# A change to a kernel

A Trainium2 kernel in raw Bass. Each change is traced through the code before it is run; then its result is given, and at the end why.

## The inputs

The reference program's inputs, by name, type and shape:

~~~text
x: float32 [4, 1024, 256]
ctx_768: float32 [4, 77, 192]
mask_BxS2_bk0: bool [4, 77]
L0_xattn_ln_x_g: float32 [192]
L0_xattn_ln_x_b: float32 [192]
L0_xattn_ln_l_g: float32 [256]
L0_xattn_ln_l_b: float32 [256]
L0_xattn_qn_g: float32 [64]
L0_xattn_kn_g: float32 [64]
L0_xattn_Wq: float32 [256, 256]
L0_xattn_Wkv: float32 [512, 192]
L0_xattn_Wlkv: float32 [512, 256]
L0_xattn_Wo: float32 [256, 256]
L0_xattn_bo: float32 [256]
L0_ffn_gate_w: float32 [64, 256]
L0_ffn_gate_bias: float32 [64]
L0_ffn_w_gate: float32 [64, 256, 128]
L0_ffn_w_up: float32 [64, 256, 128]
L0_ffn_w_down: float32 [64, 128, 256]
~~~

## The kernel

This version passes the check below. Parts that the changes do not touch are left out, as marked.

~~~python
from contextlib import ExitStack
import numpy as np
import concourse.bass as bass
from concourse import mybir
F32 = mybir.dt.float32
F32R = mybir.dt.float32r
BF16 = mybir.dt.bfloat16
U32 = mybir.dt.uint32
I32 = mybir.dt.int32
U8 = mybir.dt.uint8
ALU = mybir.AluOpType
ACT = mybir.ActivationFunctionType
AX = mybir.AxisListType
P = 128
B, S, D = 4, 1024, 256
NCTX, DCTX = 77, 192
H, DH = 4, 64
PR = H // 2
TPB = S // P
QT = 4
QW = QT * P
NKT = TPB + 1
NCP = NCTX + 1
NK = S + NCP
VW = DH + 1
VP = 3 * DH
NSC = 3
E, TOPK, G, TG, CAP = 64, 8, 8, 4, 256
EG = E // G
I = 128
ROUTE_SCALE = 2.5
NTOK = B * S
DUMP = CAP
ROW = D + 1 + E
LN_EPS = 1e-5
RMS_EPS = 1e-8
BIG = 1e30
MAGIC = 0x5F3759DF
SIDE = 3
RING = 8
JOIN_PARTS = 8
W_FREE = (16, 22, 39)
W_BUFS = W_FREE[-1]
NPR = 3
KEY_PAIRS = (NKT + 1) // 2
def key_order(b):
    return (0, 1, 2, 3, 4, 5, 6, 7, TPB) if b == 0 else (4, 5, 6, 7, 0, 1, 2, 3, TPB)
COST = {"z": {"act": 0.6}, "ln_turn": {"pe": 0.25, "act": 0.95}, "qk": {"pe": 1.75, "act": 1.2},
        "v": {"pe": 0.9, "act": 0.4, "dve": 0.7}, "rs": {"dve": 0.7}, "norm": {"pool": 1.8}, "norm_q": {"pool": 1.5},
        "hi": {"act": 1.7}, "lo": {"pool": 1.3}, "ql": {"pool": 1.8}, "q_turn": {"pe": 0.45, "act": 0.6},
        "k_turn": {"pe": 0.45, "act": 0.6}, "kv_done": {}, "stats": {"dve": 0.9}, "x_next": {},
        "max": {"pe": 0.45, "dve": 1.4}, "max_ctx": {"pe": 0.6, "dve": 0.5}, "neg": {"dve": 0.4},
        "qb": {"pe": 0.9, "act": 1.2}, "residual": {"pool": 3.2}, "proj": {"pe": 0.9, "dve": 1.1}, "store": {},
        "hn_scale": {"dve": 0.7}, "hn": {"act": 0.6}, "hn_turn": {"pe": 0.25, "act": 0.4},
        "logits": {"pe": 0.45, "act": 0.25}, "gates": {"dve": 0.9}, "group_sums": {"dve": 2.2}, "groups": {"dve": 0.9},
        "group_ids": {"dve": 0.9}, "mask_groups": {"dve": 1.2}, "bar_groups": {"dve": 0.9}, "best": {"dve": 0.9},
        "replace": {"dve": 1.2}, "chosen": {"dve": 0.8}, "count": {"dve": 0.8}, "pos": {"pe": 0.6, "dve": 0.9},
        "slots": {"dve": 1.5}, "slot_ids": {"dve": 0.4}, "weights": {"dve": 1.2}, "scale_weights": {"dve": 1.0},
        "scat": {"pool": 1.2}, "scale": {"dve": 1.3}, "lag": {}}
SCORES, VALUES, COPIES = {"pe": 0.95, "act": 1.2}, {"pe": 1.75}, {"act": 2.4}
SLOT = 2.4
STATS_PIECES = 9
CHOICE = ("gates", "group_sums", "groups", "group_ids", "mask_groups", "bar_groups", "best", "replace", "chosen",
          "count", "pos", "slots", "slot_ids", "weights", "scale_weights")
FILLS = 4
HALF_SCATTERS = 16 * QT * TOPK
PHASE = 2 * NKT * PR
KEY_PACE = 4
ROOM = 1
START = -60
HALVES = ((0, QT // 2), (QT // 2, QT))
LAST = (B - 1, 1, PR - 1)
def passes_of(blk):
    return HALVES if blk == LAST else ((0, QT),)
class Plan:
    def __init__(self):
        self.tasks, self.units, self.steps, self.blocks, self.passes = [], [], [], [], []
        self.slots, self.load, self.at, self.newest, self.routed = {}, {}, {}, {}, []
        order = [(b, x, pr) for b in range(B) for x in range(2) for pr in range(PR)]
        n_slots = PHASE * 2 * B
        last = n_slots - 2 * NKT
        for g in range(n_slots):
            if g < last:
                self.fill(g, SCORES if g % 2 == 0 else VALUES)
            else:
                self.fill(g, {e: (SCORES.get(e, 0.0) + VALUES.get(e, 0.0)) / 2 for e in ("pe", "act")})
            if g % (2 * NKT) == 2 * NKT - 1:
                self.fill(g, COPIES)
        steps = [(*blk, kt, *part) for blk in order for part in passes_of(blk) for kt in range(NKT)]
        value_slot = [2 * n + 1 if 2 * n + 1 < last else last + n - last // 2 for n in range(len(steps))]
        self.keys(0, START, START, 3)
        self.maxima((0, 0, 0), START, -3)
        for n, blk in enumerate(order[:-1]):
            self.scales(blk, 2 * NKT * (n + 1), 0, QT)
        for n, part in enumerate(HALVES):
            self.scales(LAST, last + NKT * (n + 1), *part)
        self.put(("residual", 0, 0), 0)
        for b in range(B):
            a = 2 * PHASE * b
            for n, blk in enumerate([(b, 0, 1), (b, 1, 0), (b, 1, 1)]):
                self.maxima(blk, a + 2 * NKT * n, a + 2 * NKT * (n + 1) - 4)
            if b + 1 < B:
                self.stats(b + 1, a - 10 if b else a)
                self.keys(b + 1, a, a + PHASE, KEY_PACE)
                self.maxima((b + 1, 0, 0), a + PHASE + 2 * NKT, a + 2 * PHASE - 4)
            for x in range(2):
                if (b, x) != (0, 0):
                    self.route((b, 0) if x else (b - 1, 1), a + PHASE * x + 4)
        for n, part in enumerate(HALVES):
            self.route((B - 1, 1), last + NKT * (n + 1), *part)
        for g in range(START, 0):
            for t in self.slots.get(g, ()):
                self.add(*t)
        self.add("scores", *steps[0])
        n = 0
        for g in range(n_slots):
            if (g % 2 == 0 or g >= last) and n + 1 < len(steps):
                self.add("scores", *steps[n + 1])
            done = value_slot[n] == g
            if done:
                self.add("values", *steps[n])
                n += 1
            for t in self.slots.get(g, ()):
                self.add(*t)
            if done and steps[n - 1][3] == NKT - 1:
                self.add("o_copy", *steps[n - 1][:3], *steps[n - 1][4:])
        for g in sorted(self.slots):
            if g >= n_slots:
                for t in self.slots[g]:
                    self.add(*t)
    def fill(self, g, cost):
        for e, c in cost.items():
            at = g
            while c > 0:
                have = self.load.get((e, at), 0.0)
                part = min(c, max(SLOT - have, 0.0))
                self.load[(e, at)] = have + part
                c -= part
                at += 1
    def put(self, t, first, after=(), room=ROOM):
        first = max([first, self.newest.get(t[0], first)] + [self.at[k] + hop for k, hop in after])
        cost = COST[t[0]]
        def over(g):
            return max([0.0] + [self.load.get((e, g), 0.0) + c - SLOT for e, c in cost.items()])
        g = min(range(first, first + room + 1), key=over)
        self.slots.setdefault(g, []).append(t)
        for e, c in cost.items():
            self.load[(e, g)] = self.load.get((e, g), 0.0) + c
        self.at[t] = self.newest[t[0]] = g
        return g
    def chain(self, tasks, first, after=(), pace=0):
        for n, t in enumerate(tasks):
            self.put(t, first + int(pace * n), after)
            after = [(t, 0 if n + 1 < len(tasks) and set(COST[tasks[n + 1][0]]) == set(COST[t[0]]) else 1)]
        return after
    def scales(self, blk, first, q0, q1):
        self.chain([("scale", *blk, q) for q in range(q0, q1)], first + 1, pace=1)
    def stats(self, b, first):
        self.put(("x_next", b), first, [(("z", b - 1, TPB), 1)])
        self.chain([("stats", b, n) for n in range(STATS_PIECES)], first, [(("x_next", b), 4)])
    def keys(self, b, first, free, pace):
        begin = max(first, self.at[("stats", b, STATS_PIECES - 1)] + 1 if b else first)
        for pair in range(KEY_PAIRS):
            tiles = key_order(b)[2 * pair:2 * pair + 2]
            for j in tiles:
                n = key_order(b).index(j)
                self.put(("z", b, j), begin + int(pace * n), [(("v", b, key_order(b)[n - 2]), 1)] if n >= 2 else [])
                self.put(("ln_turn", b, j), first, [(("z", b, j), 1)])
                read = [(("lo", b, pair - 2), 1), (("ql", b, pair - 2), 1)] if pair >= 2 else []
                self.put(("qk", b, j), first, [(("ln_turn", b, j), 1)] + read)
                self.put(("v", b, j), first, [(("qk", b, j), 1)])
            after = self.chain([("rs", b, pair, n) for n in range(4)], first, [(("v", b, tiles[-1]), 1)])
            after = self.chain([("norm", b, pair)] + ([("norm_q", b, pair)] if pair < KEY_PAIRS - 1 else []), first, after)
            turned = [(("k_turn", b, key_order(b)[2 * pair - 1]), 1), (("ql", b, pair - 1), 1)] if pair else []
            self.put(("hi", b, pair), first, after + turned)
            self.put(("lo", b, pair), first, [(("hi", b, pair), 1)])
            if pair < KEY_PAIRS - 1:
                late = free if tiles[0] < QT else first
                self.put(("ql", b, pair), late, [(("lo", b, pair), 0)])
                for j in tiles:
                    self.put(("q_turn", b, j), late, [(("hi", b, pair), 1)])
            for j in tiles:
                self.put(("k_turn", b, j), first, [(("lo", b, pair), 1)])
        self.put(("kv_done", b), first, [(("k_turn", b, TPB), 1), (("ql", b, KEY_PAIRS - 2), 0)])
    def maxima(self, blk, first, due):
        b, x, pr = blk
        halves = (0, 1) if b == 0 else (1, 0)
        tasks = [("max", b, x, pr, t, half) for half in halves for t in range(QT)]
        tasks += [("max_ctx", b, x, 2 * pr), ("max_ctx", b, x, 2 * pr + 1)]
        if first > 0:
            first = max(first, self.at[("kv_done", b)] + 1)
        pace = max(due - 3 - first, 0) / len(tasks)
        after = [(("neg", *self.last_blk), 1)] if first > 0 else []
        for n, t in enumerate(tasks):
            made = [(("k_turn", b, QT * t[5] + QT - 1 if t[0] == "max" else TPB), 1), (("q_turn", b, QT * x + QT - 1), 1)]
            self.put(t, first + int(pace * n), after + made, 1)
        self.put(("neg", *blk), first, [(tasks[-1], 1), (tasks[-3], 1)], 0)
        self.put(("qb", *blk), first, [(("neg", *blk), 1), (("ql", b, KEY_PAIRS - 2), 1)], 0)
        self.last_blk = blk
    def route(self, half, first, t0=0, t1=QT):
        b, x = half
        parts = [(t, t + 1) for t in range(t0, t1)] if t0 else [(t0, t1)]
        after = self.chain(self.route_tasks(b, x, t0, t1), first, [(("scale", b, x, PR - 1, t1 - 1), 1)])
        for part in parts:
            tasks = [(kind, b, x, *part) for kind in CHOICE]
            self.routed = self.chain(tasks, first, after + self.routed)
            for q in range(*part):
                for k in range(TOPK):
                    n = (q - part[0]) * TOPK + k
                    wait = n // 2 if (b, x) >= (B - 2, 1) else n
                    self.put(("scat", b, x, q, k), self.at[tasks[-1]] + 1 + wait, self.routed, 2)
    def add(self, kind, *args):
        if kind in ("ln_turn", "qk", "v", "q_turn", "k_turn", "max_ctx", "proj", "hn_turn", "logits", "pos"):
            self.units.append((kind, *args))
        if kind in ("max", "qb"):
            self.units += [(kind, *args, i) for i in range(2)]
        if kind == "scores":
            self.steps.append(args)
            if args[3] == 0:
                self.passes.append(args[:3] + args[4:])
                if args[4] == 0:
                    self.blocks.append(args[:3])
        self.tasks.append((kind, *args))
    def route_tasks(self, b, x, t0, t1):
        tiles = range(t0, t1)
        out = [("proj", b, x, t) for t in tiles]
        if t1 == QT:
            out.append(("store", b, x))
        out += [("hn_scale", b, x, n, t0, t1) for n in range(4)]
        out += [("hn", b, x, t) for t in tiles]
        if (b, x) != (B - 1, 1):
            out.append(("residual", b, 1) if x == 0 else ("residual", b + 1, 0))
        for t in tiles:
            out.append(("hn_turn", b, x, t))
            if t > t0:
                out.append(("logits", b, x, t - 1))
        return out + [("logits", b, x, t1 - 1)]
def build(nc, a, out):
    with ExitStack() as ctx:
        def sem(name):
            return ctx.enter_context(nc.semaphore(name))
        slot_rows = nc.dram_tensor("slot_rows", [E * CAP, ROW], F32).ap()
        odd_sum = nc.dram_tensor("odd_sum", [NTOK + DUMP, D], F32).ap()
        names = ["x_loaded", "ctx_loaded", "wqkv_in", "wkvx_in", "qk_g_in", "misc_in", "mask_loaded", "mask_made",
                 "const_made", "empty_made", "pads_made", "filled", "vec_step", "pool_step", "stats_done", "z_made", "unit_full",
                 "emptied_act", "emptied_vec", "squares_summed", "rs_made", "normed", "hi_made", "lo_made", "ql_made",
                 "kb_copied0", "kb_copied1", "neg_made", "scores_full", "probs_made", "values_done",
                 "o_copied", "o_scaled", "xres_loaded", "xres_based", "x2_stored", "hn_scaled", "hn_made", "sel_made",
                 "slots_made", "rows_made", "scattered0", "scattered1",
                 *[f"w_early{n}" for n in range(3)], *[f"w_loaded{n}" for n in range(W_BUFS)],
# ... lines 251 to 253 left out
def rsqrt(v, link, x, shifted, y, t, pieces=range(4)):
    if 0 in pieces:
        link(v.tensor_scalar(shifted, x.bitcast(U32), 1, None, ALU.logical_shift_right))
        link(v.tensor_scalar(y.bitcast(I32), shifted, -1.0, float(MAGIC), ALU.mult, ALU.add))
    for n in pieces:
        if n > 0:
            link(v.scalar_tensor_tensor(t, y, -0.5, y, ALU.mult, ALU.mult))
            link(v.tensor_tensor(t, t, x, ALU.mult))
            link(v.scalar_tensor_tensor(y, t, 1.5, y, ALU.add, ALU.mult))
def layernorm_stats(v, link, s, m, b, piece):
    eps_v, scale, scale2, half, shifted = (m[n] for n in ("st_v", "ln_s", "st_r", "st_t", "st_i"))
    mean, var = m["mv"][:, :, 0], m["mv"][:, :, 1]
    lat = slice(0, TPB)
# ... lines 267 to 275 left out
    elif piece == 3:
        for j in range(NKT):
            rj = P if j < TPB else NCTX
            i = v.bn_aggr(m["mv"][0:rj, j, :], m["bn"][0:rj, j, :])
        link(i)
    elif piece == 4:
        link(v.tensor_scalar(eps_v[:], var, LN_EPS, None, ALU.add))
        rsqrt(v, link, eps_v[:], shifted[:], scale[:], half[:], (0, 1))
    elif piece == 5:
        rsqrt(v, link, eps_v[:], shifted[:], scale[:], half[:], (2, 3))
    elif piece == 6:
        link(v.tensor_tensor(eps_v[:, lat], scale[:, lat], scale[:, lat], ALU.mult))
        link(v.tensor_tensor(eps_v[:, lat], eps_v[:, lat], var[:, lat], ALU.mult))
        link(v.tensor_scalar(eps_v[:, lat], eps_v[:, lat], LN_EPS, None, ALU.add))
        rsqrt(v, link, eps_v[:, lat], shifted[:, lat], scale2[:, lat], half[:, lat], (0,))
    elif piece == 7:
        rsqrt(v, link, eps_v[:, lat], shifted[:, lat], scale2[:, lat], half[:, lat], (1, 2))
    else:
        rsqrt(v, link, eps_v[:, lat], shifted[:, lat], scale2[:, lat], half[:, lat], (3,))
        link(v.tensor_tensor(scale[:, lat], scale[:, lat], scale2[:, lat], ALU.mult))
        v.scalar_tensor_tensor(m["ln_nb"][:], mean, -1.0, scale[:], ALU.mult, ALU.mult).then_inc(s["stats_done"], 1)
def program(nc, a, out, slot_rows, odd_sum, s, ctx):
    def sb(name, shape, dt=F32):
        return ctx.enter_context(nc.sbuf_tensor(name, shape, dt))
    with ExitStack() as first:
        def sb_first(name, shape, dt=F32):
            return first.enter_context(nc.sbuf_tensor(name, shape, dt))
        pool_mem = sb_first("pool", [P, PR * NKT * VP + TPB * D + 4 * 2 * D])
        K = [sb_first("K0", [P, H, NK], F32R), sb_first("K1", [P, H, NK], F32R)]
        Q0, Q1 = sb_first("Q0", [P, H, QW], F32R), [sb_first("Q1a", [P, H, QW], F32R), sb_first("Q1b", [P, H, QW], F32R)]
# ... lines 306 to 337 left out
    token_id = sb("token_id", [P, TPB])
    x_at, raw_at = PR * NKT * VP, PR * NKT * VP + TPB * D
    V = [pool_mem[:, 0:x_at].rearrange("p (g t d) -> p g t d", g=PR, t=NKT), V1[:]]
    den = sb("den", [P, QW])
# ... lines 342 to 346 left out
    mask_row = sb("mask_row", [1, B, NCP], F32R)
    bn = sb("bn", [P, NKT, 6])
    mv = sb("mv", [P, NKT, 2])
    st_v, st_t, st_r = (sb(n, [P, NKT]) for n in ("st_v", "st_t", "st_r"))
    st_i = sb("st_i", [P, NKT], U32)
    ln_s, ln_nb = sb("ln_s", [P, NKT]), sb("ln_nb", [P, NKT])
    z = sb("z", [P, 2, D])
    lnT = sb("lnT", [P, 2, 2, P])
# ... lines 355 to 377 left out
    ps_s = ctx.enter_context(nc.psum_tensor("ps_s", [P, NSC, QW], F32))
    ps_o = ctx.enter_context(nc.psum_tensor("ps_o", [P, 2, QW], F32))
    ps_u = ctx.enter_context(nc.psum_tensor("ps_u", [P, SIDE, 512], F32))
    m = locals()
    def parts(t, count, size):
        return [t[:, size * n:size * (n + 1)] for n in range(count)]
    w_at = parts(pool_2, 8, 3 * D) + parts(K0_2, 5, 3 * D) + parts(Q1a_2, 2, 3 * D) + parts(QL1a_2, 1, 3 * D)
    w_at += parts(Q0_2, 2, 3 * D) + parts(QL0_2, 1, 3 * D) + parts(sq_2, 1, 3 * D) + parts(st_2, 2, 3 * D)
    w_at += parts(K1_2, 5, 3 * D) + parts(Kb_2, 5, 3 * D) + parts(probs_2, 4, 3 * D) + parts(Q1b_2, 2, 3 * D)
    w_at += parts(qbT1_2, 1, 3 * D)
    xr = parts(wqkv_2, 2, 2 * ROW) + parts(wkvx_2, 1, 2 * ROW) + parts(rows0_2, 2, 2 * ROW)
    xr += parts(rows1_2, 2, 2 * ROW) + parts(qbT0_2, 1, 2 * ROW)
    xr = [k.rearrange("p (t r) -> p t r", t=2) for k in xr]
    y_out = [k.rearrange("p (t d) -> p t d", t=2) for k in parts(V1_2, 6, 2 * D) + parts(oT_2, 2, 2 * D)]
    xT = [k.rearrange("p (c q) -> p c q", c=2) for k in parts(QL1b_2, 2, 2 * CAP)]
    silu, hid = parts(xres_2, 4, CAP)[0:2], parts(xres_2, 4, CAP)[2:4]
    row_ids = sb("row_ids", [P, RING, 2], U32)
    ps_x, ps_g, ps_y = (k.rearrange("p b (t q) -> p b t q", t=2) for k in (ps_s[:, 0:2], ps_u[:, 0:2], ps_o[:, 0:2]))
    slots_dram = slot_rows.rearrange("(e p t) r -> e p t r", p=P, t=2)
    plan = Plan()
    units, steps, blocks = plan.units, plan.steps, plan.blocks
    unit_no = {u: i for i, u in enumerate(units)}
    step_no = {u: i for i, u in enumerate(steps)}
    block_no = {u: i for i, u in enumerate(blocks)}
    pass_no = {u: i for i, u in enumerate(plan.passes)}
    logit_units = [u for u in units if u[0] == "logits"]
    turn_units = [u for u in units if u[0] == "hn_turn"]
    pos_units = [u for u in units if u[0] == "pos"]
    part_no = {(*u[1:3], q): n for n, u in enumerate(pos_units) for q in range(u[3], u[4])}
    def owner(u):
        return "vec" if u[0] in ("max", "max_ctx", "proj", "pos") else "act"
    emptied = []
    for i, u in enumerate(units):
        emptied.append(sum(owner(w) == owner(u) for w in units[:i + 1]))
    def bank(u):
        return ps_u[:, unit_no[u] % SIDE, :]
    def wait_full(eng, u):
        eng.wait_ge(s["unit_full"], unit_no[u] + 1)
    def wait_empty(eng, u):
        eng.wait_ge(s["emptied_" + owner(u)], emptied[unit_no[u]])
    def wait_pass(eng, blk, q0, q1):
        eng.wait_ge(s["values_done"], NKT * (pass_no[(*blk, q0, q1)] + 1))
    def wait_block(eng, blk):
        wait_pass(eng, blk, *passes_of(blk)[-1])
    def rows_of(j):
        return P if j < TPB else NCTX
    def queries(b, x):
        return (Q0, QL0) if x == 0 else (Q1[b % 2], QL1[b % 2])
    quarters = st[:].rearrange("p c a (g e) d -> p (c a g) (e d)", e=2).rearrange("p k (f d) -> p k f d", f=4)
    def raw_pairs(at):
        return raw[:, at % 2].rearrange("p c a (g e) d -> p (c a g) e d", e=2)
    def made(b, j, each=NKT, of=1):
        return each * b + key_order(b).index(j) // of
    def of_tiles(pair):
        return slice(0, 4 * PR) if pair < KEY_PAIRS - 1 else slice(2 * PR, 3 * PR)
    def ql_count(at):
        return (KEY_PAIRS - 1) * (at // KEY_PAIRS) + min(at % KEY_PAIRS + 1, KEY_PAIRS - 1)
    def keys_of(pair):
        return slice(2 * PR, of_tiles(pair).stop)
    def norms(r, at, pair):
        flat = r[:, at % 2].rearrange("p c a h -> p (c a h)")
        return flat if pair < KEY_PAIRS - 1 else flat[:, 2 * H:3 * H]
    x_dram = a["x"].rearrange("(b t p) d -> b p t d", b=B, p=P)
    out_dram = out[0:NTOK, :].rearrange("(b t p) d -> b p t d", b=B, p=P)
    empty = rows[0][:, 0:2, :]
    with ExitStack() as inner, nc.Block() as block:
        inner.enter_context(nc.allow_non_contiguous_dma(reason="small constants"))
        @block.sync
        def _(sp):
            def fill_slots(half):
                mine = slice(half * E // 2, (half + 1) * E // 2)
                sp.dma_start(slot_rows.rearrange("(e p t) r -> p e (t r)", p=P, t=2)[:, mine, :],
                             empty.rearrange("p t r -> p (t r)").unsqueeze(1).to_broadcast([P, E // 2, 2 * ROW])
                             ).then_inc(s["filled"], 16)
            def copy_kb(b, pr):
                for h in range(2 * pr, 2 * pr + 2):
                    high = slice(0, DH) if h % 2 == 0 else slice(DH, 2 * DH)
                    sp.dma_start(Kb[0:DH, h, 0:NK].bitcast(F32), K[b % 2][high, h, :].bitcast(F32)
                                 ).then_inc(s[f"kb_copied{pr}"], 16)
# ... lines 457 to 471 left out
            for t in plan.tasks:
                kind = t[0]
                if kind == "kv_done":
                    b = t[1]
                    wait_empty(sp, ("k_turn", b, NKT - 1))
                    if b:
                        wait_block(sp, (b - 1, 1, 0))
                    copy_kb(b, 0)
                    if b == 0:
                        copy_kb(0, 1)
                elif kind == "o_copy" and t[2:4] == (1, 1):
                    b = t[1]
                    if b + 1 < B:
                        wait_block(sp, t[1:4])
                        copy_kb(b + 1, 1)
                    if b == B - 2:
                        sp.wait_ge(s["z_made"], NKT * B)
                        sp.wait_ge(s["lo_made"], KEY_PAIRS * B)
                        sp.wait_ge(s["ql_made"], (KEY_PAIRS - 1) * B)
                        for e in range(W_FREE[0]):
                            sp.dma_start(w_at[e], a["wexp"][e]).then_inc(s["w_early0"], 16)
                elif kind == "o_copy" and t[1:4] == (B - 1, 0, PR - 1):
                    wait_block(sp, t[1:4])
                    sp.wait_ge(s["squares_summed"], NKT * B)
                    for e in range(W_FREE[0], W_FREE[1]):
                        sp.dma_start(w_at[e], a["wexp"][e]).then_inc(s["w_early1"], 16)
                elif kind == "store":
                    b, x = t[1:]
                    wait_empty(sp, ("proj", b, x, QT - 1))
                    sp.dma_start(out_dram[b][:, QT * x:QT * x + QT, :], xres[:]).then_inc(s["x2_stored"], 16)
                elif kind == "residual":
                    b, x = t[1:]
                    before = 2 * b + x
                    if before:
                        sp.wait_ge(s["x2_stored"], 16 * before)
                        sp.wait_ge(s["hn_made"], QT * before)
                    sp.dma_start(xres[:], x_dram[b][:, QT * x:QT * x + QT, :]).then_inc(s["xres_loaded"], 16)
                elif kind == "x_next":
                    b = t[1]
                    sp.wait_ge(s["z_made"], NKT * b)
                    sp.dma_start(xin, x_dram[b]).then_inc(s["x_loaded"], 16)
                    sp.dma_start(xctx[:], a["ctx"][b]).then_inc(s["ctx_loaded"], 16)
                    if b == 1:
# ... lines 515 to 517 left out
                        sp.dma_start(odd_sum.rearrange("(p t) d -> p t d", p=P),
                                     rows[1][:, 0:1, 0:D].to_broadcast([P, (NTOK + DUMP) // P, D])
                                     ).then_inc(s["filled"], 16)
            wait_block(sp, (B - 1, 1, PR - 1))
            for e in range(W_FREE[1], W_FREE[2]):
                sp.dma_start(w_at[e], a["wexp"][e]).then_inc(s["w_early2"], 16)
            def load_rows(e):
                sp.dma_start(xr[e % RING], slots_dram[e]).then_inc(s[f"x_in{e % RING}"], 16)
# ... lines 526 to 537 left out
        def _(pool):
            n_pool = 0
            def link(ins):
                nonlocal n_pool
                n_pool += 1
                ins.then_inc(s["pool_step"], 1)
                pool.wait_ge(s["pool_step"], n_pool)
            link(pool.memset(ident[:], 0.0))
            pool.affine_select(out=ident[:], in_=ident[:], compare_op=ALU.not_equal, fill=1.0, base=0,
                               pattern=[[-1, P]], channel_multiplier=1).then_inc(s["const_made"], 1)
            pool.memset(rows[1][:], 0.0)
# ... lines 549 to 557 left out
            link(pool.memset(ones[:], 1.0))
            pool.affine_select(out=tri[:], in_=ones[:], compare_op=ALU.is_gt, fill=0.0, base=0, pattern=[[1, P]],
                               channel_multiplier=-1)
            pool.iota(slot_base[:], pattern=[[CAP, E]], base=1, channel_multiplier=0,
# ... lines 562 to 566 left out
            def scatter(b, x, q, k):
                n = part_no[(b, x, q)]
                if k == 0:
                    pool.wait_ge(s["slots_made"], n + 1)
                    pool.wait_ge(s["rows_made"], n + 1)
                    pool.wait_ge(s["hn_made"], QT * (2 * b + x) + q + 1)
                    pool.wait_ge(s["filled"], 16 * FILLS)
                pool.indirect_dma_start(
                    out=slot_rows, out_offset=bass.IndirectOffsetOnAxis(ap=slot_idx[x][:, q, k:k + 1], axis=0),
                    in_=rows[x][:, q, :], in_offset=None, bounds_check=E * CAP - 1,
                    oob_is_err=False).then_inc(s[f"scattered{x}"], 16)
            for t in plan.tasks:
# ... lines 579 to 608 left out
                elif kind == "ql":
# ... lines 610 to 614 left out
                    if b > x:
                        wait_full(pool, ("qb", b - 1 - x, x, PR - 1, 1))
                    for i in range(2):
                        mine = slice(PR * i, PR * (i + 1))
# ... lines 619 to 650 left out
        def _(pe):
            def free_bank(u):
                if unit_no[u] >= SIDE:
                    wait_empty(pe, units[unit_no[u] - SIDE])
            pe.wait_ge(s["const_made"], 1)
            for t in plan.tasks:
# ... lines 657 to 699 left out
                elif kind == "max":
                    b, x, pr, tile, half = t[1:]
                    if (x, pr) == (0, 0):
                        wait_empty(pe, ("k_turn", b, QT * half + QT - 1))
                        wait_empty(pe, ("q_turn", b, QT - 1))
                    for i in range(2):
# ... lines 706 to 726 left out
                elif kind == "qb":
                    b, x, pr = t[1:]
                    pe.wait_ge(s["neg_made"], 2 * PR * b + PR * x + pr + 1)
                    pe.wait_ge(s["ql_made"], (KEY_PAIRS - 1) * (b + 1))
                    for hh in range(2):
# ... lines 732 to 755 left out
                elif kind == "values":
# ... lines 757 to 759 left out
                    if kt == 0:
                        if n == 0:
                            pe.wait_ge(s["pads_made"], 4)
                        else:
                            pe.wait_ge(s["o_copied"], pass_no[(b, x, pr, q0, q1)])
                    for hh in range(2):
                        pe.wait_ge(s["probs_made"], 2 * n + hh + 1)
# ... lines 767 to 769 left out
                elif kind == "proj":
                    b, x, tile = t[1:]
                    pe.wait_ge(s["o_scaled"], QT * block_no[(b, x, PR - 1)] + tile + 1)
                    if (b, x, tile) == (0, 0, 0):
                        pe.wait_ge(s["misc_in"], 16 * 4)
# ... lines 775 to 784 left out
                elif kind == "logits":
                    n = logit_units.index(t)
                    wait_empty(pe, ("hn_turn",) + t[1:])
                    for c in range(2):
                        i = pe.matmul(bank(t)[:, 0:E], hnT[:, n % 2, c, :], gate[:, c, :],
                                      start=(c == 0), stop=(c == 1))
                    i.then_inc(s["unit_full"], 1)
                elif kind == "pos":
                    n = pos_units.index(t)
                    if n == 0:
                        pe.wait_ge(s["const_made"], 2)
                    pe.wait_ge(s["sel_made"], n + 1)
                    first, end = t[3:]
                    for tile in range(first, end):
# ... lines 799 to 804 left out
            def turn(e):
                pe.wait_ge(s[f"x_in{e % RING}"], 16 * (e // RING + 1))
                if e >= 2:
                    pe.wait_ge(s["turned_copied"], e - 1)
                for k in range(2):
                    for t in range(2):
                        i = pe.transpose(ps_x[:, e % 2, k, t * P:(t + 1) * P], xr[e % RING][:, t, k * P:(k + 1) * P],
                                         ident[:])
                i.then_inc(s["rows_turned"], 1)
# ... lines 814 to 828 left out
            def down(e):
                pe.wait_ge(s["h_made"], e + 1)
                if e >= 2:
                    pe.wait_ge(s["y_made"], e - 1)
                for t in range(2):
                    i = pe.matmul(ps_y[:, e % 2, t, :], hid[e % 2][:, t * P:(t + 1) * P],
                                  w_at[e % W_BUFS][:, 4 * I:4 * I + D], start=True, stop=True)
                i.then_inc(s["y_full"], 1)
# ... lines 837 to 846 left out
        def _(act):
            for t in plan.tasks:
# ... lines 849 to 890 left out
                elif kind == "v":
                    b, j = t[1:]
                    rj = rows_of(j)
                    if j == key_order(b)[0] and b >= 2:
                        wait_block(act, (b - 2, 1, PR - 1))
                    v_pairs = V[b % 2].rearrange("p g t (k d) -> p g t k d", d=DH)
                    act.activation(v_pairs[0:rj, :, j, 0:3:2, :], bank(t)[0:rj, 0:D].rearrange(
                        "p (g k d) -> p g k d", g=PR, k=2), ACT.Copy).then_inc(s["emptied_act"], 1)
                elif kind == "hi":
                    b, pair = t[1:]
# ... lines 901 to 905 left out
                    if pair < KEY_PAIRS - 1:
                        act.activation(quarters[:, 0:2 * PR, 1:3, :], raw_pairs(at)[:, 0:2 * PR], ACT.Copy)
                    mine = of_tiles(pair)
                    act.activation(quarters[:, mine, 0:4:3, :], raw_pairs(at)[:, mine], ACT.Copy
                                   ).then_inc(s["hi_made"], 1)
                elif kind == "q_turn":
                    b, j = t[1:]
                    dst, _ = queries(b, j // QT)
                    at = j % QT
                    if b and j == 0:
                        wait_block(act, (b - 1, 0, PR - 1))
                    act.activation(dst[:, :, at * P:(at + 1) * P], bank(t).rearrange("p (h q) -> p h q", h=H), ACT.Copy
                                   ).then_inc(s["emptied_act"], 1)
# ... lines 919 to 933 left out
                elif kind == "scores":
                    b, x, pr, kt, q0, q1 = t[1:]
                    n, mine = step_no[t[1:]], slice(P * q0, P * q1)
                    if n >= NPR:
                        act.wait_ge(s["values_done"], n - NPR + 1)
                    if b == 0 and kt == TPB:
                        act.wait_ge(s["mask_made"], 1)
                    rk = rows_of(kt)
                    for hh in range(2):
                        u = 2 * n + hh
                        act.wait_ge(s["scores_full"], u + 1)
                        if kt < TPB:
                            act.activation(probs[:, n % NPR, hh, mine], ps_s[:, u % NSC, mine], ACT.Exp
                                           ).then_inc(s["probs_made"], 1)
                        else:
                            act.activation(probs[0:rk, n % NPR, hh, mine], ps_s[0:rk, u % NSC, mine], ACT.Exp,
                                           bias=mask_bias[:, b:b + 1]).then_inc(s["probs_made"], 1)
                elif kind == "o_copy":
                    b, x, pr, q0, q1 = t[1:]
                    n, mine = block_no[t[1:4]], slice(P * q0, P * q1)
                    wait_pass(act, t[1:4], q0, q1)
                    if pr == 0 and n:
                        wait_full(act, ("proj", *blocks[n - 1][:2], QT - 1))
                    if n:
                        act.wait_ge(s["o_scaled"], QT * n)
                    for hh in range(2):
                        own, other = slice(DH * hh, DH * (hh + 1)), slice(DH * (1 - hh), DH * (2 - hh))
                        act.activation(oT[own, pr, mine], ps_o[own, hh, mine], ACT.Copy)
                        i = act.activation(den[own, mine], ps_o[other, hh, mine], ACT.Copy)
                    i.then_inc(s["o_copied"], 1)
                elif kind == "hn":
                    b, x, tile = t[1:]
                    part = [q0 for q0, q1 in passes_of((b, x, PR - 1))]
                    if tile in part:
                        act.wait_ge(s["hn_scaled"], 2 * b + x + 1 + part.index(tile))
                    if tile == 0:
                        if b == 0:
                            act.wait_ge(s["filled"], 16 * FILLS)
                        else:
                            act.wait_ge(s[f"scattered{x}"], HALF_SCATTERS * b)
                    act.activation(rows[x][:, tile, 0:D], xres[:, tile, :], ACT.Identity,
                                   scale=c_y[:, tile:tile + 1], bias=c_nb[:, tile:tile + 1]).then_inc(s["hn_made"], 1)
                elif kind == "hn_turn":
                    n = turn_units.index(t)
                    if n >= 2:
                        wait_full(act, logit_units[n - 2])
                    act.activation(hnT[:, n % 2, :, :], bank(t)[:, 0:2 * P].rearrange("p (c q) -> p c q", c=2),
                                   ACT.Copy).then_inc(s["emptied_act"], 1)
                elif kind == "logits":
                    b, x, tile = t[1:]
                    if tile == 0 and 2 * b + x:
                        act.wait_ge(s["sel_made"], 2 * b + x)
                    act.activation(th[:, tile, :], bank(t)[:, 0:E], ACT.Tanh, scale=0.5
                                   ).then_inc(s["emptied_act"], 1)
            def copy(e):
                act.wait_ge(s["rows_turned"], e + 1)
                if e >= 2:
                    act.wait_ge(s["gate_up"], e - 1)
                act.activation(xT[e % 2], ps_x[:, e % 2, :, :], ACT.Copy).then_inc(s["turned_copied"], 1)
            def gate_of(e):
                act.wait_ge(s["gate_up"], e + 1)
                if e >= 2:
                    act.wait_ge(s["h_made"], e - 1)
                act.activation(silu[e % 2], ps_g[:, e % 2, 0, :], ACT.Silu).then_inc(s["silu_made"], 1)
            copy(0)
            copy(1)
            gate_of(0)
# ... lines 1001 to 1005 left out
        def _(v):
            n_vec = 0
            def link(ins):
                nonlocal n_vec
                n_vec += 1
                ins.then_inc(s["vec_step"], 1)
                v.wait_ge(s["vec_step"], n_vec)
# ... lines 1013 to 1027 left out
            n_part = 0
            for t in plan.tasks:
                kind = t[0]
                if kind in ("max_ctx", "proj", "pos"):
                    wait_full(v, t)
                if kind in CHOICE:
                    b, x = t[1:3]
                    tiles = slice(*t[3:])
# ... lines 1036 to 1040 left out
                elif kind == "v":
# ... lines 1042 to 1044 left out
                    c0 = 0 if j < TPB else 1
                    v.tensor_reduce(rs_v[:, pair % 2, c0:2, key_order(b).index(j) % 2, :],
                                    sq[:, at % 2, H * c0:2 * H, :].rearrange("p (c h) d -> p c h d", h=H), AX.X, ALU.add
                                    ).then_inc(s["squares_summed"], 1)
                elif kind == "rs":
                    b, pair, piece = t[1:]
                    at = KEY_PAIRS * b + pair
                    r, y, half, shifted = (norms(k, at, pair) for k in (rs_v, rs_y, rs_t, rs_i))
                    if piece == 0:
                        v.wait_ge(s["squares_summed"], NKT * b + min(2 * pair + 2, NKT))
                        if at >= 2:
                            v.wait_ge(s["normed"], at - 1)
                        link(v.tensor_scalar(r, r, 1.0 / DH, RMS_EPS ** 2, ALU.mult, ALU.max))
                    rsqrt(v, link, r, shifted, y, half, (piece,))
                    if piece == 3:
                        v.sem_inc(s["rs_made"], 1)
# ... lines 1061 to 1093 left out
                elif kind == "hn_scale":
# ... lines 1095 to 1100 left out
                    if piece == 3:
                        v.scalar_tensor_tensor(c_nb[:, t0:t1], mvC[:, t0:t1, 0], -1.0, c_y[:, t0:t1], ALU.mult, ALU.mult
                                               ).then_inc(s["hn_scaled"], 1)
                elif kind == "gates":
                    n_part += 1
                    wait_empty(v, ("logits", b, x, tiles.stop - 1))
                    link(v.tensor_scalar(sc_, th[:, tiles, :], 1.0, 0.5, ALU.add, ALU.mult))
                    link(v.tensor_tensor(sfc_, sc_, gate_bias[:].unsqueeze(1).to_broadcast([P, n_tiles, E]), ALU.add))
# ... lines 1109 to 1157 left out
                elif kind == "count":
                    for q in range(*t[3:]):
                        i = v.tensor_tensor(carry[:, q + 1, :], carry[:, q, :], selb[:, q, :], ALU.add)
                        if q < tiles.stop - 1:
                            link(i)
                    i.then_inc(s["sel_made"], 1)
                elif kind == "pos":
                    if n_part == 1:
# ... lines 1166 to 1170 left out
                elif kind == "slots":
                    wait_empty(v, ("pos", *t[1:]))
                    v.wait_ge(s["sel_made"], n_part)
                    if tiles.stop == QT:
                        link(v.tensor_copy(carry[:, 0, :], carry[:, QT, :]))
# ... lines 1176 to 1198 left out
            def hidden(e):
                v.wait_ge(s["silu_made"], e + 1)
                if e >= 2:
                    v.wait_ge(s["y_full"], e - 1)
                v.tensor_tensor(hid[e % 2], silu[e % 2], ps_g[:, e % 2, 1, :], ALU.mult).then_inc(s["h_made"], 1)
            def weigh(e):
                r = e % RING
                v.wait_ge(s["y_full"], e + 1)
                if e >= RING:
                    v.wait_ge(s[f"added{e % 2}"], 32 * ((e - RING) // 2 + 1))
                for t in range(2):
                    v.tensor_scalar(y_out[r][:, t, :], ps_y[:, e % 2, t, :], xr[r][:, t, D + 1 + e:D + 2 + e], None, ALU.mult)
                v.tensor_copy(row_ids[:, r, :].unsqueeze(2), xr[r][:, :, D:D + 1]).then_inc(s["y_made"], 1)
# ... lines 1212 to 1216 left out
def kernel(x, ctx_768, mask_BxS2_bk0, L0_xattn_ln_x_g, L0_xattn_ln_x_b, L0_xattn_ln_l_g, L0_xattn_ln_l_b,
# ... lines 1218 to 1221 left out
    def chunks(wt, rows):
        return wt.reshape(-1, rows, wt.shape[-1]).transpose(1, 0, 2)
# ... lines 1224 to 1247 left out
    for name, value in data.items():
        arrays[f"in_{name}"] = np.ascontiguousarray(value)
        aps[name] = nc.dram_tensor(f"in_{name}", value.shape, mybir.dt.from_np(value.dtype),
                                   kind="ExternalInput").ap()
    out = nc.dram_tensor("out_rows", (NTOK + DUMP, D), F32, kind="ExternalOutput").ap()
# ... lines 1253 to 1256 left out
~~~

## The check

Each version is built for the chip and then run in the instruction-level simulator with its race detector on. The run must end, and the outputs must be finite and agree with the reference within bounds. A version can fail by a data race, a semaphore race, a deadlock, NaN or inf, wrong values, a read of memory that it has not written, or a refusal by the build. The simulator fills memory that was never written with NaN and refuses most reads of bytes that still belong to an earlier tile. The race detector takes semaphore waits and drains, with what follows from them, as order. Queue order serves between TensorE's matmuls and transposes, except in the row-tile case below; on another engine it does not order a compute instruction's write after an earlier compute instruction's read, whatever the distance. It also counts as data races, when nothing orders them, two engines on one PSUM bank and 32-partition quadrant, reads included; two matmuls from different row tiles of one tiling mode into one bank and quadrant; and two Pool instructions in which different Q7 cores both read or both write the same 16 partitions, the cores being counted from each operand's start partition. A wait on an engine's compute instruction covers its earlier compute instructions. Most reads of SBUF or PSUM bytes last written under another tensor's name are refused, padding included.

## Change 1, to the kernel above

~~~diff
--- before.py
+++ after.py
@@ -62,6 +62,7 @@
 STATS_PIECES = 9
 CHOICE = ("gates", "group_sums", "groups", "group_ids", "mask_groups", "bar_groups", "best", "replace", "chosen",
           "count", "pos", "slots", "slot_ids", "weights", "scale_weights")
+ROUTING = ("proj", "store", "hn_scale", "hn", "residual", "hn_turn", "logits", *CHOICE)
 FILLS = 4
 HALF_SCATTERS = 16 * QT * TOPK
 PHASE = 2 * NKT * PR
@@ -69,31 +70,36 @@
 ROOM = 1
 START = -60
 HALVES = ((0, QT // 2), (QT // 2, QT))
-LAST = (B - 1, 1, PR - 1)
 def passes_of(blk):
-    return HALVES if blk == LAST else ((0, QT),)
+    b, x, pr = blk
+    return HALVES if b == B - 1 and pr == PR - 1 else ((0, QT),)
 class Plan:
     def __init__(self):
         self.tasks, self.units, self.steps, self.blocks, self.passes = [], [], [], [], []
         self.slots, self.load, self.at, self.newest, self.routed = {}, {}, {}, {}, []
         order = [(b, x, pr) for b in range(B) for x in range(2) for pr in range(PR)]
         n_slots = PHASE * 2 * B
-        last = n_slots - 2 * NKT
-        for g in range(n_slots):
-            if g < last:
-                self.fill(g, SCORES if g % 2 == 0 else VALUES)
-            else:
-                self.fill(g, {e: (SCORES.get(e, 0.0) + VALUES.get(e, 0.0)) / 2 for e in ("pe", "act")})
-            if g % (2 * NKT) == 2 * NKT - 1:
-                self.fill(g, COPIES)
-        steps = [(*blk, kt, *part) for blk in order for part in passes_of(blk) for kt in range(NKT)]
-        value_slot = [2 * n + 1 if 2 * n + 1 < last else last + n - last // 2 for n in range(len(steps))]
+        steps, value_slot = [], []
+        for n, blk in enumerate(order):
+            split = passes_of(blk)
+            for i, part in enumerate(split):
+                steps += [(*blk, kt, *part) for kt in range(NKT)]
+                if len(split) == 1:
+                    value_slot += [2 * NKT * n + 2 * kt + 1 for kt in range(NKT)]
+                else:
+                    value_slot += [2 * NKT * n + NKT * i + kt for kt in range(NKT)]
+            for g in range(2 * NKT * n, 2 * NKT * (n + 1)):
+                if len(split) == 1:
+                    self.fill(g, SCORES if g % 2 == 0 else VALUES)
+                else:
+                    self.fill(g, {e: (SCORES.get(e, 0.0) + VALUES.get(e, 0.0)) / 2 for e in ("pe", "act")})
+            self.fill(2 * NKT * (n + 1) - 1, COPIES)
         self.keys(0, START, START, 3)
         self.maxima((0, 0, 0), START, -3)
-        for n, blk in enumerate(order[:-1]):
-            self.scales(blk, 2 * NKT * (n + 1), 0, QT)
-        for n, part in enumerate(HALVES):
-            self.scales(LAST, last + NKT * (n + 1), *part)
+        for n, blk in enumerate(order):
+            split = passes_of(blk)
+            for i, (q0, q1) in enumerate(split):
+                self.scales(blk, 2 * NKT * n + 2 * NKT * (i + 1) // len(split), q0, q1)
         self.put(("residual", 0, 0), 0)
         for b in range(B):
             a = 2 * PHASE * b
@@ -104,19 +110,20 @@
                 self.keys(b + 1, a, a + PHASE, KEY_PACE)
                 self.maxima((b + 1, 0, 0), a + PHASE + 2 * NKT, a + 2 * PHASE - 4)
             for x in range(2):
-                if (b, x) != (0, 0):
-                    self.route((b, 0) if x else (b - 1, 1), a + PHASE * x + 4)
-        for n, part in enumerate(HALVES):
-            self.route((B - 1, 1), last + NKT * (n + 1), *part)
+                if (b, x) != (0, 0) and (b, x) != (B - 1, 1):
+                    self.route((b, 0) if x else (b - 1, 1), a + PHASE * x + 4, 0, QT)
+        for x in range(2):
+            for i, (q0, q1) in enumerate(HALVES):
+                self.route((B - 1, x), 2 * PHASE * (B - 1) + PHASE * (x + 1) + NKT * (i - 1), q0, q1)
         for g in range(START, 0):
             for t in self.slots.get(g, ()):
                 self.add(*t)
         self.add("scores", *steps[0])
         n = 0
         for g in range(n_slots):
-            if (g % 2 == 0 or g >= last) and n + 1 < len(steps):
+            done = value_slot[n] == g
+            if (not done or value_slot[n - 1] == g - 1) and n + 1 < len(steps):
                 self.add("scores", *steps[n + 1])
-            done = value_slot[n] == g
             if done:
                 self.add("values", *steps[n])
                 n += 1
@@ -151,7 +158,9 @@
     def chain(self, tasks, first, after=(), pace=0):
         for n, t in enumerate(tasks):
             self.put(t, first + int(pace * n), after)
-            after = [(t, 0 if n + 1 < len(tasks) and set(COST[tasks[n + 1][0]]) == set(COST[t[0]]) else 1)]
+            nxt = tasks[n + 1][0] if n + 1 < len(tasks) else ""
+            hurried = t[1] == B - 1 and t[0] in ROUTING and nxt not in ("hn_turn", "logits", "pos")
+            after = [(t, 0 if nxt and (hurried or set(COST[nxt]) == set(COST[t[0]])) else 1)]
         return after
     def scales(self, blk, first, q0, q1):
         self.chain([("scale", *blk, q) for q in range(q0, q1)], first + 1, pace=1)
@@ -197,9 +206,9 @@
         self.put(("neg", *blk), first, [(tasks[-1], 1), (tasks[-3], 1)], 0)
         self.put(("qb", *blk), first, [(("neg", *blk), 1), (("ql", b, KEY_PAIRS - 2), 1)], 0)
         self.last_blk = blk
-    def route(self, half, first, t0=0, t1=QT):
+    def route(self, half, first, t0, t1):
         b, x = half
-        parts = [(t, t + 1) for t in range(t0, t1)] if t0 else [(t0, t1)]
+        parts = [(t, t + 1) for t in range(t0, t1)] if x and t0 else [(t0, t1)]
         after = self.chain(self.route_tasks(b, x, t0, t1), first, [(("scale", b, x, PR - 1, t1 - 1), 1)])
         for part in parts:
             tasks = [(kind, b, x, *part) for kind in CHOICE]
@@ -228,7 +237,7 @@
             out.append(("store", b, x))
         out += [("hn_scale", b, x, n, t0, t1) for n in range(4)]
         out += [("hn", b, x, t) for t in tiles]
-        if (b, x) != (B - 1, 1):
+        if t1 == QT and (b, x) != (B - 1, 1):
             out.append(("residual", b, 1) if x == 0 else ("residual", b + 1, 0))
         for t in tiles:
             out.append(("hn_turn", b, x, t))
@@ -400,6 +409,7 @@
     step_no = {u: i for i, u in enumerate(steps)}
     block_no = {u: i for i, u in enumerate(blocks)}
     pass_no = {u: i for i, u in enumerate(plan.passes)}
+    scaled_no = {(*k[1:3], k[4]): n for n, k in enumerate(t for t in plan.tasks if t[0] == "hn_scale" and t[3] == 3)}
     logit_units = [u for u in units if u[0] == "logits"]
     turn_units = [u for u in units if u[0] == "hn_turn"]
     pos_units = [u for u in units if u[0] == "pos"]
@@ -963,9 +973,8 @@
                     i.then_inc(s["o_copied"], 1)
                 elif kind == "hn":
                     b, x, tile = t[1:]
-                    part = [q0 for q0, q1 in passes_of((b, x, PR - 1))]
-                    if tile in part:
-                        act.wait_ge(s["hn_scaled"], 2 * b + x + 1 + part.index(tile))
+                    if (b, x, tile) in scaled_no:
+                        act.wait_ge(s["hn_scaled"], scaled_no[(b, x, tile)] + 1)
                     if tile == 0:
                         if b == 0:
                             act.wait_ge(s["filled"], 16 * FILLS)
@@ -982,7 +991,7 @@
                 elif kind == "logits":
                     b, x, tile = t[1:]
                     if tile == 0 and 2 * b + x:
-                        act.wait_ge(s["sel_made"], 2 * b + x)
+                        act.wait_ge(s["sel_made"], sum(u[1:3] < (b, x) for u in pos_units))
                     act.activation(th[:, tile, :], bank(t)[:, 0:E], ACT.Tanh, scale=0.5
                                    ).then_inc(s["emptied_act"], 1)
             def copy(e):
~~~

### Trace

1. Hunks in the diff's order.
- `ROUTING` is new: a tuple of task kinds, used only by `chain`.
- `passes_of` loses `LAST`. A block is split when `b == B - 1 and pr == PR - 1`, so (3,0,1) joins (3,1,1). This reaches every user of `passes_of`, `plan.passes`, `steps` and the `o_copy` tasks.
- `steps`, `value_slot`, the `fill` calls and the `scales` loop are rebuilt per block.
- `route` calls: (3,0) and (3,1) are each routed in two halves after the loop. Parts become single tiles only if `x and t0`.
- The emission loop decides when to add `scores` from `done` and the previous value slot.
- `chain` allows hop 0 for hurried routing tasks.
- The residual is appended only when `t1 == QT`.
- `scaled_no` is new; ACT's `hn` waits use it on `hn_scaled`.
- ACT's `logits` wait on `sel_made` counts entries of `pos_units`.

2. Emission loop: is every step's `scores` added exactly once? In a plain block slot 2n is not done and adds step n+1. Slot 2n+1 is done, and the previous value slot is g-2, so nothing is added. At g=1, `value_slot[-1]` is the last slot, 575, not 0.
The split block (3,0,1) is number 13, slots 468 to 503. At 468 `done` holds and `value_slot[n-1]` is 467, so n+1 is added, and likewise at every slot to 503. There the added step is the first of (3,1,0). Slot 504 is not done and adds the second; 505 is done with predecessor 503, so it adds nothing.
The final value slot is 575 and the loop ends there, so `value_slot[n]` never runs past its end. The counts agree.

3. `sel_made`: does ACT's wait match? Half-blocks (0,0) to (2,1) give one pos unit each, six in all. (3,0) gives (0,2) and (2,4), and (3,1) gives (0,2), (2,3), (3,4). For (3,0) tile 0 the wait is 6; for (3,1) it is 8. `count` increments once per part, so both values are exact.

4. `hn_scaled`: the piece-3 task is `("hn_scale", b, x, 3, t0, t1)`, so the key is (b, x, t0). (3,0,0) maps to 6 and waits for 7; (3,0,2) maps to 7 and waits for 8; (3,1,0) waits for 9. The increment sits on each piece-3 instruction. This closes.

5. `carry` across the new parts: part (0,2) writes `carry[:, 1]` and `carry[:, 2]`, the last unlinked, and `slots` then waits `sel_made` at `n_part`. Part (2,4) starts from `carry[:, 2]`. `self.routed` puts its choice chain later than the first part's. The copy to `carry[:, 0]` happens only if `tiles.stop == QT`. In order.

6. `residual` (3,1): SP waits for `x2_stored` at 16*7 and `hn_made` at 28. `store` (3,0) is appended only in the second half, before `residual`, and `hn` tiles 0 to 3 give 28. This closes by `sp.wait_ge(s["hn_made"], QT * before)`.

7. `o_copy` on ACT and PE: PE waits for `o_copied` at `pass_no`, and `o_copied` rises once per pass. ACT uses `wait_pass(act, t[1:4], q0, q1)`. The two passes of (3,0,1) write columns 0:256 and 256:512 of `oT` and `den`. Counts per pass stay consistent in the printed lines. The `scale` handler is left out.

8. What else consumes `o_copy` tasks? The loop adds one for each pass end: `self.add("o_copy", *steps[n - 1][:3], *steps[n - 1][4:])`. Hence ("o_copy", 3, 0, 1, 0, 2) near slot 476 and ("o_copy", 3, 0, 1, 2, 4) at slot 503, correcting the first figure: the first pass ends at 468+9-1 = 476 and the second at 485, if `value_slot` advances by `NKT * i + kt`, with NKT = 9. A block then spans 2*NKT = 18 slots, so block 13 covers 234 to 251, the passes end at 242 and 251, and n_slots is PHASE*2*B = 36*8 = 288. The slot numbers of step 2 are twice too large; its parity argument is unaffected.

9. SP's branch is `elif kind == "o_copy" and t[1:4] == (B - 1, 0, PR - 1):`. Both tasks have `t[1:4] == (3, 0, 1)`, so does it run twice? The preceding branch needs `t[2:4] == (1, 1)`, and here it is (0, 1), so it does not intercept. Nothing in the branch tests q0 or q1. Before the change the block had one pass and the branch ran once; now it runs twice.

First run: `wait_block(sp, t[1:4])` takes the last pass, (2,4), so SP stops until the second pass's values are done. Could that hang? The second pass is made by PE and ACT. The SP task still to come for this half, `store` (3,0), belongs to the second routing part and is not needed by those values. `residual` (3,0) was put in the route of (2,1). No cycle shows.

Then `squares_summed` at 36 is awaited and e = 16 to 21 go out: w_at[16], [17] over Q0, [18] over QL0, [19] over sq, [20], [21] over st, six DMAs incrementing `w_early1` by 16 each.

10. Second run: both waits are already met, so SP issues the same six `sp.dma_start(w_at[e], a["wexp"][e])` again. No wait on `w_early1` stands between, and the printed SP branches show none for it. Two DMAs therefore write the same bytes of w_at[16] with nothing ordering them. The Trainium skill's DMA page says that two DMAs on one queue start in order but an earlier write may still be unfinished, and that only the completion semaphore orders them. Equal contents do not remove an unordered write pair.

11. Follow-on: `w_early1` reaches 192 where six DMAs gave 96. The consumer's wait is in left-out lines. If it awaits 96, increments of the second batch can help meet it, a semaphore race, and the repeated writes could overlap matmul reads of those weights. Both come at the expert phase, later than the double write.

12. The first `o_copy` branch for b = 3, x = 1 also sees two tasks, but `b + 1 < B` and `b == B - 2` are false, so it does nothing there.

13. Weighing: the plan, counts and waits of the routing hold. The double issue on SP is certain on every schedule, since both tasks are in the list and the second finds its waits satisfied. First met should be the unordered writes into w_at[16..21]; a semaphore race on `w_early1` is the next candidate. The forecast is a data race.

Verdict before the run: it fails with a data race (chance of passing: 4 in 100).

### Result

The version failed with a data race.

~~~text
RaceCondition: Single-core race (core 0)
WRITE(again3) without proper synchronization with prior op WRITE(again3) that updates w_early1 to 16, but this WRITE only waited on w_early1 >= 0. Both are SDMA packets (numbered per (queue, engine) ring, over the whole run, in the order their producers registered them): prior is packets on HWDGE queue of SP (qSPDynamicHW) engines 0,1,2,3,4,5,6,7,8,9,10,11,12,13,14,15 (#70 on engine 0); current is packets on HWDGE queue of SP (qSPDynamicHW) engines 0,1,2,3,4,5,6,7,8,9,10,11,12,13,14,15 (#76 on engine 0): same ring (engine 0), but no packet from #70 up to (not including) #76 carries DMB or WB,  [cut]
Prior Instruction I-159 :  SP DMACopy wait:S[squares_summed]>=36 out=[dt.float32@again3_set:[[2048, 128], [1, 768]]] in=[dt.float32@in_wexp_set+1572864:[[768, 128], [1, 768]]] queue=qSPDynamicHW mode=Copy oob_is_err=True cce_op=AluOpType.bypass single_packet=False ant_dge_precooked=True  update:S[w_early1]+=16
Current Instruction I-167 :  SP DMACopy wait:S[squares_summed]>=36 out=[dt.float32@again3_set:[[2048, 128], [1, 768]]] in=[dt.float32@in_wexp_set+1572864:[[768, 128], [1, 768]]] queue=qSPDynamicHW mode=Copy oob_is_err=True cce_op=AluOpType.bypass single_packet=False ant_dge_precooked=True  update:S[w_early1]+=16
~~~

## Trying a fix

Steps 9 and 10 found it. I-159 and I-167 are both the load of `e = 16`: 1572864 is 16 times 128 times 768. Packets #70 and #76 lie six apart, the six loads of `range(W_FREE[0], W_FREE[1])`. The message is cut after "WB,". One pass must issue them.

~~~diff
--- before.py
+++ after.py
@@ -501,5 +501,5 @@
                         for e in range(W_FREE[0]):
                             sp.dma_start(w_at[e], a["wexp"][e]).then_inc(s["w_early0"], 16)
-                elif kind == "o_copy" and t[1:4] == (B - 1, 0, PR - 1):
+                elif kind == "o_copy" and t[1:4] == (B - 1, 0, PR - 1) and t[5] == QT:
                     wait_block(sp, t[1:4])
                     sp.wait_ge(s["squares_summed"], NKT * B)
~~~

Only the task that ends at `QT` now enters the branch, so each of the six weights is loaded once and `w_early1` ends at 96 again. `wait_block` already named that last pass, so no reader loses its protection. The `(1, 1)` branch issues nothing for b = 3. The remaining risk is a second fault in left-out handlers of `scale`, `hn_scale`, `pos` or `slots`, which now meet half-blocks of (3, 0); the printed counts favour a pass. Chance of passing: 77 in 100.

The patched version passed the check.

The run confirms that the patched version passes the check; it was not run on a chip. The patch cures the fault: the six loads are issued once, and the split of (3, 0, 1) stays. It gives up no overlap, since `wait_block` already held the first task's loads for the last pass. The `t[2:4] == (1, 1)` branch also meets two tasks for b = 3, but both of its guards are false there, so it needs no mending.

## Why change 1 failed

The deciding rule comes from the Trainium skill's DMA page: one queue does not order two writes, and a wait for the first DMA's full completion count does. Equal bytes do not change that. In the original kernel the same branch stood, but `LAST` split only (3,1,1), so the branch met a single task and its body ran once.

On a chip, the two writes carry identical bytes, so their order alone changes nothing. The doubled increments could let a wait pass before the first batch has landed, but the consumer's wait is left out: unclear, not run.

The trace in hindsight. Steps 9 and 10 decided it.

Step 2 is false in "slots 468 to 503": block 13 covers 234 to 251, and "575" is 287. Its "467", "504" and "505" are false too: they are 233, 252 and 253, and the predecessor "503" is 251. Step 8 first gives "476", "503" and "485", all false, before 242 and 251. Its "twice too large" fits 468 but not 503 or 575. The parity argument survives.

Step 11 rests on a left-out consumer wait. Its count, 192 against 96, is right; the patched version issues six DMAs, so 96, and lacks that fault. The patched version's pass supports the counts of steps 3, 4 and 6 in the simulator.

To carry over. When a change splits a block into several passes, check every handler that matches a per-pass task by block alone: its body runs once per pass, and repeated DMAs into the same bytes need a completion wait between them.
